# A change to a kernel

A Trainium2 kernel in raw Bass. Each change is traced through the code before it is run; then its result is given, and at the end why.

## The inputs

The reference program's inputs, by name, type and shape:

~~~text
x: float32 [32, 64, 256]
ctx_2048: float32 [32, 64, 256]
mask_BxS2_ik0: int32 [32, 64]
L0_attn_Wq: float32 [256, 256]
L0_attn_Wk: float32 [256, 256]
L0_attn_Wv: float32 [256, 256]
L0_attn_Wo: float32 [256, 256]
L0_xattn_Wq: float32 [256, 256]
L0_xattn_bq: float32 [256]
L0_xattn_Wk: float32 [256, 256]
L0_xattn_bk: float32 [256]
L0_xattn_Wv: float32 [256, 256]
L0_xattn_bv: float32 [256]
L0_xattn_Wo: float32 [256, 256]
L0_xattn_bo: float32 [256]
L0_xattn_ln_gamma: float32 [256]
L0_xattn_ln_beta: float32 [256]
L0_xattn_residual_scale: float32 []
L0_ffn_w_gate_up: float32 [2048, 256]
L0_ffn_w_down: float32 [256, 1024]
~~~

## The kernel

This version passes the check below. Parts that the changes do not touch are left out, as marked.

~~~python
from contextlib import ExitStack
import numpy as np
import concourse.bass as bass
from concourse import mybir
F32 = mybir.dt.float32
BF16 = mybir.dt.bfloat16
I32 = mybir.dt.int32
ALU = mybir.AluOpType
ACT = mybir.ActivationFunctionType
AX = mybir.AxisListType
P = 128
B, S, C = 32, 64, 256
NT = B * S // P
NB = P // S
CC = C // P
H, D = 16, 16
NP = H // 2
PC = NP // CC
VW = 2 * D + 2
F = 1024
FC = F // P
HALF = F // 2
BANK = 512
SCALE = 1.0 / float(np.sqrt(D))
CLIP = 50.0 / SCALE
BIG = 1e30
EPS = 1e-5
ROUND = 1.5 * 2.0 ** 23
QMAX = 127.0
RS_MAX = 0.3
def decoder_layer(nc, xs, ctxT, mask, wq1, wk1, wv1, wo1, wq2, wk2, wv2, wo2, bq, bk, bv, bo, gamma, beta, rscale,
                  wgu, wdn, out):
    ctx = ExitStack()
    with ctx:
        def sb(name, shape, dt=F32):
            return ctx.enter_context(nc.sbuf_tensor(name, shape, dt))
        def sem(name):
            return ctx.enter_context(nc.semaphore(name))
        w_sb = {n: sb(n, [P, CC, C]) for n in ("wq1", "wk1", "wv1", "wo1", "wq2", "wk2", "wv2", "wo2")}
# ... lines 40 to 48 left out
        ident, identb = sb("ident", [P, P]), sb("identb", [P, P], BF16)
# ... lines 50 to 54 left out
        xin, xres, xnA = sb("xin", [P, C]), sb("xres", [P, C]), sb("xnA", [P, C])
        x1, x1b, xnB = sb("x1", [P, C]), sb("x1b", [P, C]), sb("xnB", [P, C])
        x2, x2c, xnC, xrC = sb("x2", [P, C]), sb("x2c", [P, C]), sb("xnC", [P, C]), sb("xrC", [P, C])
        xqC = sb("xqC", [P, C], BF16)
        stats = {s: sb("stats" + s, [P, 6]) for s in "ABCD"}
        mv = {s: sb("mv" + s, [P, 2]) for s in "ABCD"}
        veps = {s: sb("veps" + s, [P, 1]) for s in "ABCD"}
        rstd = {s: sb("rstd" + s, [P, 1]) for s in "ABCD"}
        xnTA, xnTB, ctx_sb = sb("xnTA", [P, CC, P]), sb("xnTB", [P, CC, P]), sb("ctx_sb", [P, CC, P])
        xqT = sb("xqT", [P, CC, P], BF16)
        qT, kbd = sb("qT", [P, CC, NB, S]), sb("kbd", [P, CC, NB, 2, S])
        kT, qbd = sb("kT", [P, CC, NB, S]), sb("qbd", [P, CC, NB, 2, S])
        vA = sb("vA", [P, NB, NP, VW])
        vB = sb("vB", [P, NP, 2, NB, D + 1])
        negmax = sb("negmax", [P, H])
        sc = {s: sb("sc" + s, [P, PC, CC * P]) for s in "AB"}
        prob = {s: sb("prob" + s, [P, PC, CC * P]) for s in "AB"}
        probT = sb("probT", [P, PC, CC, NB, S])
        dsum = sb("dsum", [P, NP, 2])
        rsum = {s: sb("rsum" + s, [P, NP, 2]) for s in "AB"}
        onA, onB = sb("onA", [P, NP, 2, D]), sb("onB", [P, NB, NP, D])
        oT = {s: sb("oT" + s, [P, CC, P]) for s in "AB"}
        yD, uD = sb("yD", [P, C]), sb("uD", [P, C])
        amax, xmul, sx, sx2 = sb("amax", [P, 2]), sb("xmul", [P, 1]), sb("sx", [P, 2]), sb("sx2", [P, 3])
        th, hh, hr = sb("th", [P, F]), sb("hh", [P, F]), sb("hr", [P, F])
        hmax, hsc = sb("hmax", [P, 2]), sb("hsc", [P, 4])
        hq = sb("hq", [P, F], BF16)
        hT = sb("hT", [P, FC, P], BF16)
        fin = sb("fin", [P, C])
        psum = ctx.enter_context(nc.psum_tensor("psum", [P, 8 * BANK], F32))
        def bank(n, width=BANK):
            return psum[:, n * BANK:n * BANK + width]
        def bank16(n, width):
            return psum[:, n * BANK:(n + 1) * BANK].bitcast(BF16)[:, 0:width]
        def four_banks(n):
            return psum[:, n * BANK:(n + PC) * BANK].rearrange("p (r w) -> p r w", r=PC)[:, :, 0:CC * P]
        s_w = {n: sem("loaded_" + n) for n in ("wk2", "wv2", "wq1", "wk1", "wv1", "wo1", "wq2", "wo2", "wgu", "wdn")}
        s_small = sem("small_inputs_loaded")
        s_chain = sem("setup_chain_dve")
        s_pchain = sem("setup_chain_pool")
        s_const = sem("constants_built")
        s_par = sem("parameters_ready")
        s_wsum = sem("weight_sums_ready")
# ... lines 98 to 100 left out
        names = """x_loaded ctx_loaded xres_copied hi_copied x1b_ready x2_copied out_stored
            statsA statsB statsC statsD mvA mvB mvC mvD vepsA vepsB vepsC vepsD rstdA rstdB rstdC rstdD
            xnA_ready xnB_ready xnC_ready xn_t_A xn_t_B xq_t xnT_A_ready xnT_B_ready xqT_ready
            k2_done v2_done k2_ready v2_ready qk1_done qk1_ready v1_done v1_ready q2_done q2_ready
            smax_done negmax_ready sub_done stB_done p_t_0 p_t_1 pT0_ready pT1_ready clip_done expA_done expB_done
            pvA_done pvB_done dsum_ready rsumA_ready rsumB_ready onA_ready onB_ready o_t_A o_t_B oTA_ready oTB_ready
            yA_done yB_done x1_ready yD_ready uD_ready x2_ready amax_ready xclip_ready xrecip_ready xmul_ready sx_ready sx2_ready xr_ready xq_ready
            up0_done up1_done tanh0_done tanh1_done u0_done u1_done h0_done h1_done hs1_done hs2_done hs3_done
            hs4_done hk_ready hd_ready hr_done hq_done h_t hT_ready down_done fin_ready""".split()
        sems = {n: sem(n) for n in names}
        class Tiles:
            def __init__(self, eng, base):
                self.base = base
                self.kept = {} if isinstance(base, int) else {n: eng.to_reg(base + n) for n in range(CD, L + 2) if n}
            def count(self, tile_offset):
                if isinstance(self.base, int):
                    n = min(self.base + tile_offset + 1, NT)
                    return n if n > 0 else None
                return self.kept.get(tile_offset + 1, self.base)
        def need(eng, tiles, name, tile_offset):
            n = tiles.count(tile_offset)
            if n is not None:
                eng.wait_ge(sems[name], n)
        def settled(eng):
            eng.wait_ge(s_const, 1)
        L, A, KV, BB, CT, CD = 3, 2, 2, 1, 0, -1
        def live(base, stage):
            return True if not isinstance(base, int) else 0 <= base + stage < NT
        def is_first(base, stage):
            return isinstance(base, int) and base + stage == 0
        def rounds(eng, body, before_ffn=None):
            for i in range(-L, 2):
                if i == 0 and before_ffn:
                    before_ffn()
                body(i, Tiles(eng, i))
            with eng.Fori(2, NT - L) as i:
                body(i, Tiles(eng, i))
            for i in range(NT - L, NT + 1):
                body(i, Tiles(eng, i))
        block = ctx.enter_context(nc.Block())
        @block.sync
        def _(sp):
            sp.dma_start(xin[:], xs[0]).then_inc(sems["x_loaded"], 16)
            for n, src in (("wq1", wq1), ("wk1", wk1), ("wv1", wv1)):
                sp.dma_start(w_sb[n][:], src).then_inc(s_w[n], 16)
            sp.dma_start(ctx_sb[:], ctxT[0]).then_inc(sems["ctx_loaded"], 16)
            for n, src in (("wo1", wo1), ("wk2", wk2), ("wv2", wv2), ("wq2", wq2), ("wo2", wo2)):
                sp.dma_start(w_sb[n][:], src).then_inc(s_w[n], 16)
            def body(i, t):
                if live(i, L) and not is_first(i, L):
                    need(sp, t, "xnA_ready", A)
                    need(sp, t, "xres_copied", A)
                    sp.dma_start(xin[:], xs[i + L]).then_inc(sems["x_loaded"], 16)
                if live(i, CD):
                    need(sp, t, "fin_ready", CD)
                    sp.dma_start(out[i + CD], fin[:]).then_inc(sems["out_stored"], 16)
                if live(i, KV + 1) and not is_first(i, KV + 1):
                    need(sp, t, "v2_done", KV)
                    sp.dma_start(ctx_sb[:], ctxT[i + KV + 1]).then_inc(sems["ctx_loaded"], 16)
            rounds(sp, body)
            sp.wait_ge(sems["out_stored"], 16 * NT)
        @block.gpsimd
        def _(pool):
            done = [0]
            def step(ins):
                done[0] += 1
                ins.then_inc(s_pchain, 1)
                pool.wait_ge(s_pchain, done[0])
# ... lines 169 to 191 left out
            def rsqrt(t, s, stage):
                settled(pool)
                need(pool, t, "mv" + s, stage)
                pool.tensor_scalar(veps[s][:], mv[s][:, 1:2], EPS, None, ALU.add).then_inc(sems["veps" + s], 1)
                need(pool, t, "veps" + s, stage)
                pool.tensor_tensor(rstd[s][:], veps[s][:], nhalf[:], ALU.pow).then_inc(sems["rstd" + s], 1)
            def body(i, t):
                if live(i, A):
                    settled(pool)
                    need(pool, t, "xnA_ready", A)
                    need(pool, t, "x1_ready", A - 1)
                    pool.tensor_copy(xres[:], xin[:]).then_inc(sems["xres_copied"], 1)
                if live(i, BB):
                    if is_first(i, BB):
                        pool.wait_ge(s_par, 1)
                    need(pool, t, "x1_ready", BB)
                    need(pool, t, "x2_ready", BB - 1)
                    pool.tensor_tensor(x1b[:], x1[:], beta_sb[:], ALU.add).then_inc(sems["x1b_ready"], 1)
                    settled(pool)
                    need(pool, t, "clip_done", BB - 1)
                    pool.tensor_copy(hi_cur[:], hi_all[:, bass.ds(i + BB, 1)]).then_inc(sems["hi_copied"], 1)
                if live(i, CT):
                    settled(pool)
                    need(pool, t, "fin_ready", CT - 1)
                    need(pool, t, "x2_ready", CT)
                    pool.tensor_copy(x2c[:], x2[:]).then_inc(sems["x2_copied"], 1)
                if live(i, L):
                    rsqrt(t, "A", L)
                if live(i, A):
                    rsqrt(t, "B", A)
                if live(i, BB):
                    rsqrt(t, "D", BB)
                    rsqrt(t, "C", BB)
            rounds(pool, body)
        @block.scalar
        def _(act):
            for dst, src in ((bq_sb, bq), (bk_sb, bk), (bv_sb, bv), (bo_sb, bo), (gamma_sb, gamma), (beta_sb, beta),
                             (rs_in, rscale), (mask_sb, mask)):
                act.dma_start(dst[:], src).then_inc(s_small, 16)
            act.dma_start(wgu_f[:], wgu).then_inc(s_w["wgu"], 16)
            act.dma_start(wdn_f[:], wdn).then_inc(s_w["wdn"], 16)
            act.wait_ge(s_const, 1)
            act.wait_ge(s_par, 1)
            def body(i, t):
                if live(i, A):
                    need(act, t, "xn_t_A", A)
                    need(act, t, "v1_done", A - 1)
                    act.activation(xnTA[:], bank(2, C).rearrange("p (c t) -> p c t", c=CC), ACT.Copy)\
                       .then_inc(sems["xnT_A_ready"], 1)
                if live(i, CD):
                    need(act, t, "h1_done", CD)
                    need(act, t, "hs4_done", CD)
                    need(act, t, "hq_done", CD - 1)
                    act.activation(hr[:], hh[:], ACT.Identity, bias=roundc[:], scale=hsc[:, 2:3])\
                       .then_inc(sems["hr_done"], 1)
                if live(i, A):
                    need(act, t, "qk1_done", A)
                    need(act, t, "smax_done", A - 1)
                    act.activation(qT[:], bank(1)[:, 0:C].rearrange("p (c b q) -> p c b q", c=CC, b=NB), ACT.Copy)
                    for h in range(2):
                        last = act.activation(kbd[:, :, :, h, :],
                                              bank(1)[:, C:2 * C].rearrange("p (c b k) -> p c b k", c=CC, b=NB),
                                              ACT.Copy, scale=head[:, h:h + 1])
                    last.then_inc(sems["qk1_ready"], 1)
                if live(i, BB):
                    need(act, t, "xn_t_B", BB)
                    need(act, t, "q2_done", BB - 1)
                    act.activation(xnTB[:], bank(0, C).rearrange("p (c t) -> p c t", c=CC), ACT.Copy)\
                       .then_inc(sems["xnT_B_ready"], 1)
                if live(i, CD):
                    need(act, t, "h_t", CD)
                    need(act, t, "down_done", CD - 1)
                    act.activation(hT[:], bank16(7, F).rearrange("p (c t) -> p c t", c=FC), ACT.Copy)\
                       .then_inc(sems["hT_ready"], 1)
                if live(i, BB):
                    need(act, t, "q2_done", BB)
                    need(act, t, "stB_done", BB - 1)
                    for h in range(2):
                        for c in range(CC):
                            last = act.activation(qbd[:, c, :, h, :],
                                                  bank(5)[:, c * P:(c + 1) * P].rearrange("p (b q) -> p b q", b=NB),
                                                  ACT.Identity, bias=bqm[:, c, h:h + 1], scale=head[:, h:h + 1])
                    last.then_inc(sems["q2_ready"], 1)
                if live(i, CT):
                    need(act, t, "xq_t", CT)
                    need(act, t, "up1_done", CT - 1)
                    act.activation(xqT[:], bank16(7, C).rearrange("p (c t) -> p c t", c=CC), ACT.Copy)\
                       .then_inc(sems["xqT_ready"], 1)
                if live(i, A):
                    need(act, t, "sub_done", A)
                    need(act, t, "p_t_1", A - 1)
                    act.activation(prob["A"][:], sc["A"][:], ACT.Exp, scale=SCALE).then_inc(sems["expA_done"], 1)
                if live(i, CT):
                    need(act, t, "up0_done", CT)
                    need(act, t, "sx2_ready", CT)
                    need(act, t, "u0_done", CT - 1)
                    act.activation(th[:, 0:HALF], bank(0), ACT.Tanh, scale=sx2[:, 0:1]).then_inc(sems["tanh0_done"], 1)
                if live(i, BB):
                    need(act, t, "clip_done", BB)
                    need(act, t, "pvB_done", BB - 1)
                    act.activation(prob["B"][:], sc["B"][:], ACT.Exp, scale=SCALE).then_inc(sems["expB_done"], 1)
                if live(i, A):
                    need(act, t, "p_t_0", A)
                    need(act, t, "pvA_done", A - 1)
                    act.activation(probT[:, 0:2].rearrange("p r c b q -> p (r c b q)"), bank(4), ACT.Copy)\
                       .then_inc(sems["pT0_ready"], 1)
                if live(i, CT):
                    need(act, t, "up1_done", CT)
                    need(act, t, "u1_done", CT - 1)
                    act.activation(th[:, HALF:F], bank(2), ACT.Tanh, scale=sx2[:, 0:1]).then_inc(sems["tanh1_done"], 1)
                if live(i, BB):
                    need(act, t, "o_t_B", BB)
                    need(act, t, "yB_done", BB - 1)
                    act.activation(oT["B"][:].rearrange("p h (b q) -> p b h q", b=NB),
                                   bank(1, C).rearrange("p (b h q) -> p b h q", b=NB, h=2), ACT.Copy)\
                       .then_inc(sems["oTB_ready"], 1)
                if live(i, KV):
                    need(act, t, "k2_done", KV)
                    need(act, t, "stB_done", KV - 1)
                    for c in range(CC):
                        last = act.activation(kT[:, c, :, :],
                                              bank(0)[:, c * P:(c + 1) * P].rearrange("p (b k) -> p b k", b=NB),
                                              ACT.Identity, bias=bk_sb[:, c:c + 1])
                    last.then_inc(sems["k2_ready"], 1)
                if live(i, A):
                    need(act, t, "o_t_A", A)
                    need(act, t, "yA_done", A - 1)
                    act.activation(oT["A"][:], bank(4, C).rearrange("p (c t) -> p c t", c=CC), ACT.Copy)\
                       .then_inc(sems["oTA_ready"], 1)
            rounds(act, body)
        @block.tensor
        def _(pe):
            def project(dst, x, w, n0, n1):
                for c in range(CC):
                    last = pe.matmul(dst, x[:, c, :], w[:, c, n0:n1], start=(c == 0), stop=(c == CC - 1))
                return last
            def project_t(dst, x, w):
                for o in range(CC):
                    for c in range(CC):
                        last = pe.matmul(dst[:, o * P:(o + 1) * P], w[:, c, o * P:(o + 1) * P], x[:, c, :],
                                         start=(c == 0), stop=(c == CC - 1))
                return last
            def transposes(dst, src, n, idt):
                for c in range(n):
                    last = pe.transpose(dst[:, c * P:(c + 1) * P], src[:, c * P:(c + 1) * P], idt[:])
                return last
            def scores(bank0, rows_of, cols_of):
                for c in range(CC):
                    for n in range(PC):
                        r = 32 * n
                        for b in range(NB):
                            last = pe.matmul(bank(bank0 + n)[b * S:(b + 1) * S, c * P:(c + 1) * P],
                                             rows_of[r:r + 32, c, b, :], cols_of[r:r + 32, c, b, :, :],
                                             start=(bank0 > 0), stop=True, skip_group_check=True,
                                             tile_position=(r, b * S))
                return last
            pe.wait_ge(s_const, 1)
            def body(i, t):
                if live(i, A):
                    need(pe, t, "xnA_ready", A)
                    need(pe, t, "u1_done", CT - 1)
                    transposes(bank(2), xnA, CC, ident).then_inc(sems["xn_t_A"], 1)
                if live(i, A):
                    need(pe, t, "xnT_A_ready", A)
                    need(pe, t, "oTB_ready", BB - 1)
                    if is_first(i, A):
                        pe.wait_ge(s_w["wq1"], 16)
                        pe.wait_ge(s_w["wk1"], 16)
                        pe.wait_ge(s_w["wv1"], 16)
                    project_t(bank(1)[:, 0:C], xnTA, w_sb["wq1"])
                    project_t(bank(1)[:, C:2 * C], xnTA, w_sb["wk1"]).then_inc(sems["qk1_done"], 1)
                    need(pe, t, "oTA_ready", A - 1)
                    project(bank(4, C), xnTA, w_sb["wv1"], 0, C).then_inc(sems["v1_done"], 1)
                if live(i, BB):
                    need(pe, t, "xnB_ready", BB)
                    need(pe, t, "k2_ready", KV - 1)
                    transposes(bank(0), xnB, CC, ident).then_inc(sems["xn_t_B"], 1)
                if live(i, CD):
                    need(pe, t, "hq_done", CD)
                    need(pe, t, "v2_ready", KV - 1)
                    transposes(bank16(7, F), hq, FC, identb).then_inc(sems["h_t"], 1)
                if live(i, A):
                    need(pe, t, "qk1_ready", A)
                    need(pe, t, "xnT_B_ready", BB)
                    for n in range(PC):
                        pe.matmul(bank(n, CC * P), identb[:], causal_q[:], start=True, stop=False,
                                  skip_group_check=True)
                    scores(0, qT, kbd).then_inc(sems["smax_done"], 1)
                if live(i, CD):
                    need(pe, t, "hT_ready", CD)
                    need(pe, t, "x1_ready", A - 1)
                    for c in range(FC):
                        last = pe.matmul(bank(6, C), hT[:, c, :], wdn_q[:, c, :], start=(c == 0), stop=(c == FC - 1))
                    last.then_inc(sems["down_done"], 1)
                if live(i, BB):
                    need(pe, t, "xnT_B_ready", BB)
                    need(pe, t, "yD_ready", BB - 1)
                    if is_first(i, BB):
                        pe.wait_ge(s_w["wq2"], 16)
                    project_t(bank(5), xnTB, w_sb["wq2"]).then_inc(sems["q2_done"], 1)
                if live(i, CT):
                    need(pe, t, "xq_ready", CT)
                    need(pe, t, "hT_ready", CD)
                    transposes(bank16(7, C), xqC, CC, identb).then_inc(sems["xq_t"], 1)
                if live(i, BB):
                    need(pe, t, "q2_ready", BB)
                    need(pe, t, "k2_ready", BB)
                    need(pe, t, "v1_ready", A)
                    need(pe, t, "fin_ready", CD)
                    need(pe, t, "xqT_ready", CT)
                    scores(4, kT, qbd).then_inc(sems["stB_done"], 1)
                if live(i, CT):
                    if is_first(i, CT):
                        pe.wait_ge(s_wquant, 1)
                    need(pe, t, "xqT_ready", CT)
                    need(pe, t, "sub_done", A)
                    for g in range(2):
                        for n, f0 in ((2 * g, g * HALF), (1 + 2 * g, F + g * HALF)):
                            for c in range(CC):
                                last = pe.matmul(bank(n), xqT[:, c, :], wgu_q[:, c, f0:f0 + HALF],
                                                 start=(c == 0), stop=(c == CC - 1))
                        last.then_inc(sems[f"up{g}_done"], 1)
                if live(i, A):
                    need(pe, t, "expA_done", A)
                    need(pe, t, "clip_done", BB)
                    for g in range(2):
                        transposes(bank(4 + g), prob["A"][:, 2 * g:2 * g + 2].rearrange("p r w -> p (r w)"), 4, ident)\
                            .then_inc(sems[f"p_t_{g}"], 1)
                if live(i, BB):
                    need(pe, t, "expB_done", BB)
                    need(pe, t, "v2_ready", BB)
                    for n in range(NP):
                        for h in range(2):
                            last = pe.matmul(bank(6)[h * S:(h + 1) * S, n * VW:(n + 1) * VW],
                                             prob["B"][:, n % PC, (n // PC) * P + h * S:(n // PC) * P + (h + 1) * S],
                                             vB[:, n, h, :, :], start=True, stop=True, skip_group_check=True)
                    last.then_inc(sems["pvB_done"], 1)
                if live(i, A):
                    need(pe, t, "pT0_ready", A)
                    need(pe, t, "pT1_ready", A)
                    need(pe, t, "clip_done", BB)
                    for n in range(NP):
                        for b in range(NB):
                            last = pe.matmul(bank(7)[b * S:(b + 1) * S, n * VW:(n + 1) * VW],
                                             probT[:, n % PC, n // PC, b, :], vA[:, b, n, :],
                                             start=True, stop=True, skip_group_check=True)
                    last.then_inc(sems["pvA_done"], 1)
                if live(i, BB):
                    need(pe, t, "onB_ready", BB)
                    need(pe, t, "h0_done", CT)
                    transposes(bank(1), onB[:].rearrange("p b n d -> p (b n d)"), NB, ident)\
                        .then_inc(sems["o_t_B"], 1)
                if live(i, KV):
                    pe.wait_ge(sems["ctx_loaded"], 16 * (i + KV + 1))
                    if is_first(i, KV):
                        pe.wait_ge(s_w["wk2"], 16)
                        pe.wait_ge(s_w["wv2"], 16)
                    need(pe, t, "u0_done", CT)
                    project_t(bank(0), ctx_sb, w_sb["wk2"]).then_inc(sems["k2_done"], 1)
                if live(i, BB):
                    if is_first(i, BB):
                        pe.wait_ge(s_w["wo2"], 16)
                    need(pe, t, "oTB_ready", BB)
                    need(pe, t, "pT1_ready", A)
                    for h in range(2):
                        last = pe.matmul(bank(5, C), oT["B"][:, h, :],
                                         w_sb["wo2"][:, h, :], start=(h == 0), stop=(h == 1))
                    last.then_inc(sems["yB_done"], 1)
                if live(i, A):
                    need(pe, t, "onA_ready", A)
                    need(pe, t, "pT0_ready", A)
                    transposes(bank(4), onA[:].rearrange("p n h d -> p (n h d)"), CC, ident)\
                        .then_inc(sems["o_t_A"], 1)
                if live(i, KV):
                    need(pe, t, "onA_ready", A)
                    project(bank(7, C), ctx_sb, w_sb["wv2"], 0, C).then_inc(sems["v2_done"], 1)
                if live(i, A):
                    if is_first(i, A):
                        pe.wait_ge(s_w["wo1"], 16)
                    need(pe, t, "oTA_ready", A)
                    need(pe, t, "onB_ready", BB)
                    project(bank(6, C), oT["A"], w_sb["wo1"], 0, C).then_inc(sems["yA_done"], 1)
            def weight_totals():
                pe.wait_ge(s_wsum, 2)
                pe.matmul(bank(0)[:, 0:2], ones[:], wabs[:], start=True, stop=True).then_inc(s_wtot, 1)
                pe.wait_ge(s_wscale, 1)
                pe.wait_ge(s_wquant, 1)
            rounds(pe, body, weight_totals)
        @block.vector
        def _(dve):
            done = [0]
            def step(ins):
                done[0] += 1
                ins.then_inc(s_chain, 1)
                dve.wait_ge(s_chain, done[0])
            def stats_of(s, x):
                dve.bn_stats(stats[s][:], x[:]).then_inc(sems["stats" + s], 1)
            def moments(t, s, stage):
                settled(dve)
                need(dve, t, "stats" + s, stage)
                dve.bn_aggr(mv[s][:], stats[s][:]).then_inc(sems["mv" + s], 1)
            def normalise(t, s, stage, xn, x, name):
                need(dve, t, "mv" + s, stage)
                need(dve, t, "rstd" + s, stage)
                dve.tensor_scalar(xn[:], x[:], mv[s][:, 0:1], rstd[s][:], ALU.subtract, ALU.mult)\
                   .then_inc(sems[name], 1)
            def values_A():
                for b in range(NB):
                    for h in range(2):
                        v = bank(4, C)[b * S:(b + 1) * S, :].rearrange("p (n h d) -> p n h d", n=NP, h=2)
                        last = dve.tensor_copy(vA[h * S:(h + 1) * S, b, :, h * D:(h + 1) * D], v[:, :, h, :])
                last.then_inc(sems["v1_ready"], 1)
            def values_B():
                for b in range(NB):
                    last = dve.tensor_tensor(vB[b * S:(b + 1) * S, :, :, b, 0:D].rearrange("p n h d -> p (n h) d"),
                                             bank(7, C)[b * S:(b + 1) * S, :].rearrange("p (h d) -> p h d", d=D),
                                             bv_sb[b * S:(b + 1) * S, :].rearrange("p (h d) -> p h d", d=D), ALU.add)
                last.then_inc(sems["v2_ready"], 1)
            def mix_A(t):
                o = bank(7, NP * VW).rearrange("p (n w) -> p n w", w=VW)
                need(dve, t, "pvA_done", A)
                dve.reciprocal(rsum["A"][:], o[:, :, 2 * D:VW]).then_inc(sems["rsumA_ready"], 1)
                need(dve, t, "rsumA_ready", A)
                need(dve, t, "o_t_A", A - 1)
                dve.tensor_tensor(onA[:], o[:, :, 0:2 * D].rearrange("p n (h d) -> p n h d", h=2),
                                  rsum["A"][:].unsqueeze(3).broadcast_to([P, NP, 2, D]), ALU.mult)\
                   .then_inc(sems["onA_ready"], 1)
            def mix_B(t):
                o = bank(6, NP * VW).rearrange("p (n b w) -> p n b w", b=NB, w=D + 1)
                need(dve, t, "pvB_done", BB)
                dve.tensor_scalar(dsum[:], o[:, :, :, D], 1.0 + 1e-8, None, ALU.mult).then_inc(sems["dsum_ready"], 1)
                need(dve, t, "dsum_ready", BB)
                dve.reciprocal(rsum["B"][:], dsum[:]).then_inc(sems["rsumB_ready"], 1)
                need(dve, t, "rsumB_ready", BB)
                need(dve, t, "o_t_B", BB - 1)
                dve.tensor_tensor(onB[:].rearrange("p b n d -> p n b d"), o[:, :, :, 0:D],
                                  rsum["B"][:].unsqueeze(3).broadcast_to([P, NP, NB, D]), ALU.mult)\
                   .then_inc(sems["onB_ready"], 1)
            def gate(t, g, bank_a, bank_b):
                h = hh[:, g * HALF:(g + 1) * HALF]
                need(dve, t, f"tanh{g}_done", CT)
                need(dve, t, "hr_done", CT - 1)
                dve.scalar_tensor_tensor(h, th[:, g * HALF:(g + 1) * HALF], 1.0, bank(bank_a), ALU.add, ALU.mult)\
                   .then_inc(sems[f"u{g}_done"], 1)
                need(dve, t, f"u{g}_done", CT)
                dve.tensor_tensor(h, h, bank(bank_b), ALU.mult).then_inc(sems[f"h{g}_done"], 1)
            def body(i, t):
                if live(i, CD):
                    need(dve, t, "hr_done", CD)
                    need(dve, t, "h_t", CD - 1)
                    dve.tensor_scalar(hq[:], hr[:], ROUND, QMAX, ALU.subtract, ALU.min).then_inc(sems["hq_done"], 1)
                if live(i, CT):
                    normalise(t, "C", CT, xnC, x2, "xnC_ready")
                    need(dve, t, "xnC_ready", CT)
                    dve.tensor_reduce(amax[:, 0:1], xnC[:], AX.X, ALU.max, apply_absolute_value=True)\
                       .then_inc(sems["amax_ready"], 1)
                    need(dve, t, "amax_ready", CT)
# ... lines 549 to 555 left out
                    need(dve, t, "sx_ready", CT)
                    dve.tensor_scalar(sx2[:, 0:1], sx[:, 0:1], 0.5, None, ALU.mult).then_inc(sems["sx2_ready"], 1)
                    need(dve, t, "xmul_ready", CT)
                    dve.tensor_scalar(xrC[:], xnC[:], sx[:, 1:2], ROUND, ALU.mult, ALU.add)\
                       .then_inc(sems["xr_ready"], 1)
                    need(dve, t, "xr_ready", CT)
                    need(dve, t, "xq_t", CT - 1)
                    dve.tensor_scalar(xqC[:], xrC[:], ROUND, QMAX, ALU.subtract, ALU.min).then_inc(sems["xq_ready"], 1)
                if live(i, A):
                    need(dve, t, "v1_done", A)
                    need(dve, t, "pvA_done", A - 1)
                    values_A()
                if live(i, A):
                    need(dve, t, "smax_done", A)
                    scA = four_banks(0).rearrange("p r (m k) -> p r m k", k=S)
                    dve.tensor_reduce(negmax[:].rearrange("p (r m) -> p r m", r=PC), scA, AX.X, ALU.max,
                                      negate=True).then_inc(sems["negmax_ready"], 1)
                    need(dve, t, "negmax_ready", A)
                    need(dve, t, "expA_done", A - 1)
                    nm = negmax[:].rearrange("p (r m) -> p r m", r=PC).unsqueeze(3).broadcast_to([P, PC, H // PC, S])
                    dve.tensor_tensor(sc["A"][:].rearrange("p r (m k) -> p r m k", k=S), scA, nm, ALU.add)\
                       .then_inc(sems["sub_done"], 1)
                if live(i, CD):
                    need(dve, t, "down_done", CD)
                    need(dve, t, "hd_ready", CD)
                    need(dve, t, "x2_copied", CD)
                    if not is_first(i, CD):
                        dve.wait_ge(sems["out_stored"], 16 * (i + CD))
                    dve.scalar_tensor_tensor(fin[:], bank(6, C), hsc[:, 3:4], x2c[:], ALU.mult, ALU.add)\
                       .then_inc(sems["fin_ready"], 1)
                if live(i, BB):
                    need(dve, t, "stB_done", BB)
                    need(dve, t, "hi_copied", BB)
                    need(dve, t, "expB_done", BB - 1)
                    dve.tensor_scalar(sc["B"][:], four_banks(4), -CLIP, hi_cur[:], ALU.max, ALU.min)\
                       .then_inc(sems["clip_done"], 1)
                if live(i, L):
                    dve.wait_ge(sems["x_loaded"], 16 * (i + L + 1))
                    stats_of("A", xin)
                    moments(t, "A", L)
                if live(i, CT):
                    gate(t, 0, 0, 1)
                if live(i, A):
                    need(dve, t, "p_t_1", A)
                    need(dve, t, "pvA_done", A - 1)
                    dve.tensor_copy(probT[:, 2:4].rearrange("p r c b q -> p (r c b q)"), bank(5))\
                       .then_inc(sems["pT1_ready"], 1)
# ... lines 603 to 608 left out
                if live(i, L):
                    need(dve, t, "xn_t_A", L - 1)
                    normalise(t, "A", L, xnA, xin, "xnA_ready")
                if live(i, CT):
                    need(dve, t, "h0_done", CT)
# ... lines 614 to 618 left out
                if live(i, BB):
                    need(dve, t, "yB_done", BB)
                    dve.scalar_tensor_tensor(yD[:], bank(5, C), rs_sb[:], bors[:], ALU.mult, ALU.add)\
                       .then_inc(sems["yD_ready"], 1)
                if live(i, CT):
                    need(dve, t, "hk_ready", CT)
# ... lines 625 to 627 left out
                if live(i, A):
                    need(dve, t, "yA_done", A)
                    need(dve, t, "xres_copied", A)
                    need(dve, t, "x1b_ready", A - 1)
                    dve.tensor_tensor(x1[:], bank(6, C), xres[:], ALU.add).then_inc(sems["x1_ready"], 1)
                if live(i, CT):
                    need(dve, t, "hs2_done", CT)
# ... lines 635 to 683 left out
            def quantise_weights():
                for n, (w, name) in enumerate(((wgu_f, "wgu"), (wdn_f, "wdn"))):
                    dve.wait_ge(s_w[name], 16)
                    dve.tensor_reduce(wabs[:, n:n + 1], w[:], AX.XY, ALU.add, apply_absolute_value=True)\
                       .then_inc(s_wsum, 1)
                dve.wait_ge(s_wtot, 1)
                for n, size in enumerate((2 * F * C, F * C)):
                    last = dve.tensor_scalar(wscale[:, n:n + 1], bank(0)[:, n:n + 1], 1.0 / size, EPS,
                                             ALU.mult, ALU.max)
                last.then_inc(s_wscale, 1)
                dve.wait_ge(s_wscale, 1)
                step(dve.reciprocal(wrecip[:], wscale[:]))
# ... lines 696 to 702 left out
def kernel(**inputs):
# ... lines 704 to 708 left out
    def rows(a):
        return a.reshape(NT, P, C)
    def turned(w):
        return w.T.reshape(w.shape[1] // P, P, w.shape[0]).transpose(1, 0, 2)
    def column(b):
        return b.reshape(CC, P).T
    def spread(b, n):
        return _np.broadcast_to(b.reshape(1, n), (P, n))
    def by_head(w):
        return w.T.reshape(NP, 2, D, C).transpose(0, 2, 1, 3).reshape(P, 2, C)
# ... lines 719 to 734 left out
    for name, a in arrays.items():
        a = _np.ascontiguousarray(a)
        feeds[f"in_{name}"] = a
        args.append(nc.dram_tensor(f"in_{name}", a.shape, _mybir.dt.from_np(a.dtype), kind="ExternalInput").ap())
    args.append(nc.dram_tensor("out_0", (NT, P, C), _mybir.dt.float32, kind="ExternalOutput").ap())
# ... lines 740 to 743 left out
~~~

## The check

Each version is built for the chip and then run in the instruction-level simulator with its race detector on. The run must end, and the outputs must be finite and agree with the reference within bounds. A version can fail by a data race, a semaphore race, a deadlock, NaN or inf, wrong values, a read of memory that it has not written, or a refusal by the build. The simulator fills memory that was never written with NaN and refuses most reads of bytes that still belong to an earlier tile. The race detector takes semaphore waits and drains, with what follows from them, as order. Queue order serves between TensorE's matmuls and transposes, except in the row-tile case below; on another engine it does not order a compute instruction's write after an earlier compute instruction's read, whatever the distance. It also counts as data races, when nothing orders them, two engines on one PSUM bank and 32-partition quadrant, reads included; two matmuls from different row tiles of one tiling mode into one bank and quadrant; and two Pool instructions in which different Q7 cores both read or both write the same 16 partitions, the cores being counted from each operand's start partition. A wait on an engine's compute instruction covers its earlier compute instructions. Most reads of SBUF or PSUM bytes last written under another tensor's name are refused, padding included.

## Change 1, to the kernel above

~~~diff
--- before.py
+++ after.py
@@ -84,8 +84,8 @@
         psum = ctx.enter_context(nc.psum_tensor("psum", [P, 8 * BANK], F32))
         def bank(n, width=BANK):
             return psum[:, n * BANK:n * BANK + width]
-        def bank16(n, width):
-            return psum[:, n * BANK:(n + 1) * BANK].bitcast(BF16)[:, 0:width]
+        def bank16(n, width, first=0):
+            return psum[:, n * BANK:(n + 1) * BANK].bitcast(BF16)[:, first:first + width]
         def four_banks(n):
             return psum[:, n * BANK:(n + PC) * BANK].rearrange("p (r w) -> p r w", r=PC)[:, :, 0:CC * P]
         s_w = {n: sem("loaded_" + n) for n in ("wk2", "wv2", "wq1", "wk1", "wv1", "wo1", "wq2", "wo2", "wgu", "wdn")}
@@ -233,11 +233,6 @@
             act.wait_ge(s_const, 1)
             act.wait_ge(s_par, 1)
             def body(i, t):
-                if live(i, A):
-                    need(act, t, "xn_t_A", A)
-                    need(act, t, "v1_done", A - 1)
-                    act.activation(xnTA[:], bank(2, C).rearrange("p (c t) -> p c t", c=CC), ACT.Copy)\
-                       .then_inc(sems["xnT_A_ready"], 1)
                 if live(i, CD):
                     need(act, t, "h1_done", CD)
                     need(act, t, "hs4_done", CD)
@@ -256,7 +251,7 @@
                 if live(i, BB):
                     need(act, t, "xn_t_B", BB)
                     need(act, t, "q2_done", BB - 1)
-                    act.activation(xnTB[:], bank(0, C).rearrange("p (c t) -> p c t", c=CC), ACT.Copy)\
+                    act.activation(xnTB[:], bank(7, C).rearrange("p (c t) -> p c t", c=CC), ACT.Copy)\
                        .then_inc(sems["xnT_B_ready"], 1)
                 if live(i, CD):
                     need(act, t, "h_t", CD)
@@ -275,7 +270,7 @@
                 if live(i, CT):
                     need(act, t, "xq_t", CT)
                     need(act, t, "up1_done", CT - 1)
-                    act.activation(xqT[:], bank16(7, C).rearrange("p (c t) -> p c t", c=CC), ACT.Copy)\
+                    act.activation(xqT[:], bank16(6, C, 2 * C).rearrange("p (c t) -> p c t", c=CC), ACT.Copy)\
                        .then_inc(sems["xqT_ready"], 1)
                 if live(i, A):
                     need(act, t, "sub_done", A)
@@ -318,6 +313,11 @@
                     need(act, t, "yA_done", A - 1)
                     act.activation(oT["A"][:], bank(4, C).rearrange("p (c t) -> p c t", c=CC), ACT.Copy)\
                        .then_inc(sems["oTA_ready"], 1)
+                if live(i, L):
+                    need(act, t, "xn_t_A", L)
+                    need(act, t, "v1_done", L - 1)
+                    act.activation(xnTA[:], bank(2, C).rearrange("p (c t) -> p c t", c=CC), ACT.Copy)\
+                       .then_inc(sems["xnT_A_ready"], 1)
             rounds(act, body)
         @block.tensor
         def _(pe):
@@ -335,22 +335,17 @@
                 for c in range(n):
                     last = pe.transpose(dst[:, c * P:(c + 1) * P], src[:, c * P:(c + 1) * P], idt[:])
                 return last
-            def scores(bank0, rows_of, cols_of):
-                for c in range(CC):
-                    for n in range(PC):
-                        r = 32 * n
-                        for b in range(NB):
-                            last = pe.matmul(bank(bank0 + n)[b * S:(b + 1) * S, c * P:(c + 1) * P],
-                                             rows_of[r:r + 32, c, b, :], cols_of[r:r + 32, c, b, :, :],
-                                             start=(bank0 > 0), stop=True, skip_group_check=True,
-                                             tile_position=(r, b * S))
+            def scores(bank0, rows_of, cols_of, c):
+                for n in range(PC):
+                    r = 32 * n
+                    for b in range(NB):
+                        last = pe.matmul(bank(bank0 + n)[b * S:(b + 1) * S, c * P:(c + 1) * P],
+                                         rows_of[r:r + 32, c, b, :], cols_of[r:r + 32, c, b, :, :],
+                                         start=(bank0 > 0), stop=True, skip_group_check=True,
+                                         tile_position=(r, b * S))
                 return last
             pe.wait_ge(s_const, 1)
             def body(i, t):
-                if live(i, A):
-                    need(pe, t, "xnA_ready", A)
-                    need(pe, t, "u1_done", CT - 1)
-                    transposes(bank(2), xnA, CC, ident).then_inc(sems["xn_t_A"], 1)
                 if live(i, A):
                     need(pe, t, "xnT_A_ready", A)
                     need(pe, t, "oTB_ready", BB - 1)
@@ -360,46 +355,50 @@
                         pe.wait_ge(s_w["wv1"], 16)
                     project_t(bank(1)[:, 0:C], xnTA, w_sb["wq1"])
                     project_t(bank(1)[:, C:2 * C], xnTA, w_sb["wk1"]).then_inc(sems["qk1_done"], 1)
+                if live(i, BB):
+                    need(pe, t, "xnB_ready", BB)
+                    need(pe, t, "v2_ready", KV - 1)
+                    transposes(bank(7), xnB, CC, ident).then_inc(sems["xn_t_B"], 1)
+                if live(i, A):
                     need(pe, t, "oTA_ready", A - 1)
                     project(bank(4, C), xnTA, w_sb["wv1"], 0, C).then_inc(sems["v1_done"], 1)
-                if live(i, BB):
-                    need(pe, t, "xnB_ready", BB)
+                    need(pe, t, "qk1_ready", A)
                     need(pe, t, "k2_ready", KV - 1)
-                    transposes(bank(0), xnB, CC, ident).then_inc(sems["xn_t_B"], 1)
-                if live(i, CD):
-                    need(pe, t, "hq_done", CD)
-                    need(pe, t, "v2_ready", KV - 1)
-                    transposes(bank16(7, F), hq, FC, identb).then_inc(sems["h_t"], 1)
-                if live(i, A):
-                    need(pe, t, "qk1_ready", A)
-                    need(pe, t, "xnT_B_ready", BB)
                     for n in range(PC):
                         pe.matmul(bank(n, CC * P), identb[:], causal_q[:], start=True, stop=False,
                                   skip_group_check=True)
-                    scores(0, qT, kbd).then_inc(sems["smax_done"], 1)
+                    scores(0, qT, kbd, 0)
+                if live(i, BB):
+                    need(pe, t, "xnT_B_ready", BB)
+                    need(pe, t, "yD_ready", BB - 1)
+                    if is_first(i, BB):
+                        pe.wait_ge(s_w["wq2"], 16)
+                    project_t(bank(5), xnTB, w_sb["wq2"]).then_inc(sems["q2_done"], 1)
+                if live(i, CD):
+                    need(pe, t, "hq_done", CD)
+                    need(pe, t, "xnT_B_ready", BB)
+                    transposes(bank16(7, F), hq, FC, identb).then_inc(sems["h_t"], 1)
+                if live(i, A):
+                    scores(0, qT, kbd, 1).then_inc(sems["smax_done"], 1)
                 if live(i, CD):
                     need(pe, t, "hT_ready", CD)
                     need(pe, t, "x1_ready", A - 1)
                     for c in range(FC):
                         last = pe.matmul(bank(6, C), hT[:, c, :], wdn_q[:, c, :], start=(c == 0), stop=(c == FC - 1))
                     last.then_inc(sems["down_done"], 1)
-                if live(i, BB):
-                    need(pe, t, "xnT_B_ready", BB)
-                    need(pe, t, "yD_ready", BB - 1)
-                    if is_first(i, BB):
-                        pe.wait_ge(s_w["wq2"], 16)
-                    project_t(bank(5), xnTB, w_sb["wq2"]).then_inc(sems["q2_done"], 1)
                 if live(i, CT):
                     need(pe, t, "xq_ready", CT)
-                    need(pe, t, "hT_ready", CD)
-                    transposes(bank16(7, C), xqC, CC, identb).then_inc(sems["xq_t"], 1)
+                    need(pe, t, "x1_ready", A - 1)
+                    transposes(bank16(6, C, 2 * C), xqC, CC, identb).then_inc(sems["xq_t"], 1)
                 if live(i, BB):
                     need(pe, t, "q2_ready", BB)
                     need(pe, t, "k2_ready", BB)
                     need(pe, t, "v1_ready", A)
                     need(pe, t, "fin_ready", CD)
                     need(pe, t, "xqT_ready", CT)
-                    scores(4, kT, qbd).then_inc(sems["stB_done"], 1)
+                    need(pe, t, "hT_ready", CD)
+                    scores(4, kT, qbd, 0)
+                    scores(4, kT, qbd, 1).then_inc(sems["stB_done"], 1)
                 if live(i, CT):
                     if is_first(i, CT):
                         pe.wait_ge(s_wquant, 1)
@@ -465,6 +464,10 @@
                 if live(i, KV):
                     need(pe, t, "onA_ready", A)
                     project(bank(7, C), ctx_sb, w_sb["wv2"], 0, C).then_inc(sems["v2_done"], 1)
+                if live(i, L):
+                    need(pe, t, "xnA_ready", L)
+                    need(pe, t, "u1_done", CT)
+                    transposes(bank(2), xnA, CC, ident).then_inc(sems["xn_t_A"], 1)
                 if live(i, A):
                     if is_first(i, A):
                         pe.wait_ge(s_w["wo1"], 16)
@@ -527,6 +530,7 @@
                 dve.tensor_tensor(onB[:].rearrange("p b n d -> p n b d"), o[:, :, :, 0:D],
                                   rsum["B"][:].unsqueeze(3).broadcast_to([P, NP, NB, D]), ALU.mult)\
                    .then_inc(sems["onB_ready"], 1)
+            scA = four_banks(0).rearrange("p r (m k) -> p r m k", k=S)
             def gate(t, g, bank_a, bank_b):
                 h = hh[:, g * HALF:(g + 1) * HALF]
                 need(dve, t, f"tanh{g}_done", CT)
@@ -536,6 +540,10 @@
                 need(dve, t, f"u{g}_done", CT)
                 dve.tensor_tensor(h, h, bank(bank_b), ALU.mult).then_inc(sems[f"h{g}_done"], 1)
             def body(i, t):
+                if live(i, A):
+                    need(dve, t, "v1_done", A)
+                    need(dve, t, "pvA_done", A - 1)
+                    values_A()
                 if live(i, CD):
                     need(dve, t, "hr_done", CD)
                     need(dve, t, "h_t", CD - 1)
@@ -562,19 +570,9 @@
                     need(dve, t, "xq_t", CT - 1)
                     dve.tensor_scalar(xqC[:], xrC[:], ROUND, QMAX, ALU.subtract, ALU.min).then_inc(sems["xq_ready"], 1)
                 if live(i, A):
-                    need(dve, t, "v1_done", A)
-                    need(dve, t, "pvA_done", A - 1)
-                    values_A()
-                if live(i, A):
                     need(dve, t, "smax_done", A)
-                    scA = four_banks(0).rearrange("p r (m k) -> p r m k", k=S)
                     dve.tensor_reduce(negmax[:].rearrange("p (r m) -> p r m", r=PC), scA, AX.X, ALU.max,
                                       negate=True).then_inc(sems["negmax_ready"], 1)
-                    need(dve, t, "negmax_ready", A)
-                    need(dve, t, "expA_done", A - 1)
-                    nm = negmax[:].rearrange("p (r m) -> p r m", r=PC).unsqueeze(3).broadcast_to([P, PC, H // PC, S])
-                    dve.tensor_tensor(sc["A"][:].rearrange("p r (m k) -> p r m k", k=S), scA, nm, ALU.add)\
-                       .then_inc(sems["sub_done"], 1)
                 if live(i, CD):
                     need(dve, t, "down_done", CD)
                     need(dve, t, "hd_ready", CD)
@@ -583,6 +581,12 @@
                         dve.wait_ge(sems["out_stored"], 16 * (i + CD))
                     dve.scalar_tensor_tensor(fin[:], bank(6, C), hsc[:, 3:4], x2c[:], ALU.mult, ALU.add)\
                        .then_inc(sems["fin_ready"], 1)
+                if live(i, A):
+                    need(dve, t, "negmax_ready", A)
+                    need(dve, t, "expA_done", A - 1)
+                    nm = negmax[:].rearrange("p (r m) -> p r m", r=PC).unsqueeze(3).broadcast_to([P, PC, H // PC, S])
+                    dve.tensor_tensor(sc["A"][:].rearrange("p r (m k) -> p r m k", k=S), scA, nm, ALU.add)\
+                       .then_inc(sems["sub_done"], 1)
                 if live(i, BB):
                     need(dve, t, "stB_done", BB)
                     need(dve, t, "hi_copied", BB)
~~~

### Trace

1. Hunks in order.
 - `bank16` gains `first`, a bf16 column offset.
 - ACT: the `xnTA` copy moves from first in the round at stage A to last at stage L. The `xnTB` copy reads bank 7 instead of 0. The `xqT` copy reads bank 6, bf16 columns 512 to 767, instead of bank 7.
 - PE: `scores` takes one `c`. The `xnA` transposes (bank 2) move to late in the round at stage L. The `xnB` transposes go to bank 7, before the v1 projection. The causal matmuls and scores c=0 precede q2; the `hq` transposes (bank 7) sit between; scores c=1 follow. The `xqC` transposes go to bank 6.
 - DVE: `values_A` goes first in the round; `scA` is hoisted; the subtraction moves behind `fin`.

2. Counts. In round i the stage-s wait has value i+s+1. `xn_t_A` is now incremented at stage L: round -3 gives 1. The ACT copy waits `xn_t_A` at L, so 1 in round -3, and `v1_done` at L-1, so 0 there (no wait). PE consumes `xnT_A_ready` at A, 1 in round -2. For registers in the loop, `kept` holds base + n for n in range(-1, 5) without 0, and offset L gives n=4, offset L-1 gives 3, CT gives 1. All are kept. `live(i, L)` holds through i = NT-L-1 = 12; tile 15 is last. The tail rounds from i = 13 skip it, and `live(i, A)` at i = 13 still uses tile 15.

3. Does `xnA` production precede its new transpose? DVE `normalise(t, "A", L, ...)` waits `xn_t_A` at L-1, incremented by PE in the previous round. PE in this round waits `xnA_ready` at L, behind DVE's same-round `gate` 0. PE also waits `u1_done` at CT: DVE `gate` 1, probably in the left-out lines 603 to 608. It reads bank 2 in `u1` and bank 3 in `h1`. The new transposes write bank 2. `u1_done` orders after DVE's read of `bank(2)`, if gate 1 uses banks 2 and 3 as `tanh1` reading `bank(2)` indicates; ACT's tanh1 precedes u1. Closed.

4. Bank 2 next writer: the causal matmul for n=2 in the next round. The ACT read into `xnTA` is covered by PE's `need xnT_A_ready, A` at the round start. Bank 3's `h1` read must precede the causal matmul for n=3. Formerly `x1_ready`/`xnT_B_ready` stood there, with `u1_done` only at the `xnA` transpose. Now PE waits `qk1_ready` at A. ACT's `qk1_ready` instruction comes after `hr`, which waits `h1_done` at CD, the previous round's CT. Its increment covers earlier ACT work and its waits. In round i, `h1_done` at CD equals i, tile i-1. So bank 3 is free. Closed by `need(act, t, "h1_done", CD)`.

5. Bank 0: the causal matmul for n=0 and then scores. Earlier use is k2 (KV), read by ACT into `kT`; PE waits `k2_ready` at KV-1. In round i that is i+2, incremented last round at KV. Closed. Bank 1: q/k reads by ACT are covered by `qk1_ready`. ACT's `oT["B"]` read of bank 1 is covered by `oTB_ready` at BB-1 before `project_t`. Closed.

6. The `xnB` transposes to bank 7 wait `v2_ready` at KV-1, last round's DVE read by `values_B`. Was `xnT_B` on bank 7 preceded by other readers: pvA, read by `mix_A`? PE's v2 projection waited `onA_ready` already. Closed. ACT reads bank 7, then the `hq` transposes wait `xnT_B_ready` at BB. Where CD is live and BB is not, the tail rounds (i = 15, 16): `need` clips to NT, already reached. At i=16, BB's last increment was at i=14; closed. ACT reads bank 7 into `hT` before pvA writes bank 7: the new text waits `hT_ready` at CD before scores B and, as in the passing order, in down. pvA comes after down on PE, so closed.

7. When is `xnB` ready? `xnB` (BB) is normalised on DVE in lines left out, in the previous round if `rsqrt(t,"B",A)` is guidance: Pool computes B at A. The trailing body lines are left out, but the name stage is consumed at BB and Pool's B runs at A, hence DVE produces it at round end. Overwriting `xnB` next waits there on `xn_t_B`, unseen, unchanged, and PE increments it at the same stage. Closed as far as printed.

8. ACT order against PE order, for deadlock. ACT: hr, qk1, xnTB, hT, q2, xqT, exp A. PE: q/k, xnB transposes, v1, (qk1_ready) causal, scores c0, q2, hq transposes, scores c1, down, xq, scores B. The ACT `hr` wait on `hs4_done` is last round's DVE. `hq_done` at CD: DVE now runs `values_A` first, waiting `v1_done` at A. PE does v1 before the `hq` transposes; v1 waits `oTA_ready` at A-1, which ACT issued last round before the new xnTA copy. Closed. DVE `hq` waits `hr_done`; ACT `hr` waits nothing of this round. Closed. PE's q2 waits `xnT_B_ready`, ACT's third; it waits `xn_t_B`, already issued. Then `hT` and q2 on ACT: `h_t` comes after q2_done on PE and neither needs ACT's q2 first. `xq_ready` on DVE comes before the `smax_done` wait. Closed.

9. End of round: PE order is yB, o_t_A, v2, xnA transposes, yA. ACT ends k2, oTA, xnTA. PE's transposes wait `xnA_ready` at L; DVE's `normalise A` comes before `yD` and `x1`, and waits Pool's `rstdA`. Pool in round i: `xres` copy, which waits `xnA_ready` at A (previous round) and `x1_ready` at A-1; then x1b, `x2_copied` waiting `fin_ready` at CT-1 and `x2_ready` at CT (previous round); then rsqrt A. `clip_done` at BB-1 is past. DVE's `normalise A` needs this. `u1_done` at CT precedes yA in DVE's order: `gate` 1 sits before the `yB_done` wait. Does yA depend on ACT's xnTA copy? `yA` waits `oTA_ready`, issued before it. `v1_done` at L-1 is this round's A, early. Closed.

10. `xnTA` overwrite: ACT waits `v1_done` at L-1, i+3, this round's v1 of stage A, the last reader of `xnTA`. Closed. The `xin` reload waits `xres_copied` and `xnA_ready` at A, unchanged.

11. Bank 6 carries three uses: down (fp32 columns 0 to 255), xq (bf16 columns 512 to 767, bytes 1024 to 1535), then scores B n=2. DVE's `fin` reads `bank(6, C)` after `down_done`. The `xqC` transposes on PE are issued right after down and write the same bank and all four quadrants, with waits only `xq_ready` at CT and `x1_ready` at A-1. Does anything order `fin`'s read against them? DVE's `fin` follows `smax_done` and `down_done`; PE's xq transposes follow `down_done` with no wait on `fin_ready`. `need(pe, t, "fin_ready", CD)` comes later, before scores B. ACT's read of `xqT` from bank 6 follows `xq_t`, likewise unordered against `fin`.

12. Could an indirect order exist? For xq before fin: `fin` waits `down_done`, `hd_ready`, `x2_copied`, `out_stored`. The down increment sits before the transposes on PE, so `down_done` does not cover them. `smax_done` is earlier still. `hd_ready` at CD is an earlier DVE/Pool matter; `x2_copied` depends on Pool, which waits `fin_ready` at CT-1 for the next tile, not on `xq_t`. DVE's `xq_t` wait is at CT-1, last round. For fin before xq: `xq_ready` is incremented before `fin` on DVE. So no order either way. Skill page on PSUM: two engines on one bank and quadrant collide even at disjoint columns. The check names that as a data race. It first arises when both CD and CT are live: i=1 (CD tile 0, CT tile 1), in every round after it.

13. The accumulate bits: the 2-byte transposes clear the whole bank's bits, per the PSUM page, but down has stopped; data stays. Scores B start anew. At column 512 the word is aligned and counts are even, so values stay right. Bank 4 at v1 and bank 5 at q2 keep their waits (`oTA_ready`, `yD_ready`). Scores B with c split issue the same sequence.

14. Scores A split: between c=0 and c=1 PE runs q2 and the `hq` transposes on banks 5 and 7, not 0 to 3. The has_written bits of banks 0 to 3 are untouched. Row tiles land in different banks. Closed. `sub` delayed behind `fin`: `sub_done` is awaited by PE before the gate-up matmuls, after scores B waits `fin_ready`, which no longer waits `sub`. Closed.

15. Weighing: the waits appear acyclic on the printed lines, and values look unaffected. The bank 6 pair, PE transposes and ACT copy against DVE's `fin` read, has nothing between them from round 1 onward on every schedule. The forecast is that the race detector reports a data race there.

Verdict before the run: it fails with a data race (chance of passing: 6 in 100).

### Result

The version failed with a data race.

~~~text
PsumBankConflict: PSUM bank conflict (core 0): DVE READ(psum) and the earlier PE WRITE(psum) both use PSUM bank 6, partitions 0-31, and nothing orders them: the earlier instruction is PE instruction #349 and engine DVE is only synchronized with PE instructions through #347.
Prior Instruction I-1169 :  PE Matmult out=[dt.bfloat16@psum_set+6784:[[8192, 128], [1, 128]]] in=[dt.bfloat16@identb_set:[[128, 128], [1, 128]], dt.bfloat16@xqC_set+128:[[256, 128], [1, 128]]] start_tensor_calc=True stop_tensor_calc=True is_transpose=True tile_size=(128, 128) tile_position=(0, 0)  update:S[xq_t]++1
Current Instruction I-2099 : DVE TensorScalarPtr wait:S[x2_copied]>=1 out=[dt.float32@fin_set:[[256, 128], [1, 256]]] in=[dt.float32@psum_set+3072:[[4096, 128], [1, 256]], dt.float32@hsc_set+3:[[4, 128], [1, 1]], dt.float32@x2c_set:[[256, 128], [1, 256]]] op0=AluOpType.mult reverse0=False op1=AluOpType.add reverse1=False apply_transpose=False is_tensor_scalar_addr=False is_scalar_tensor_tensor=True is_tensor_tensor_scan=False negate_second_output=False  update:S[fin_ready]++1
~~~

## Trying a fix

Steps 11 and 12 found this fault. PE #349 is the second `xqC` transpose; its offset 6784 is bank 6, bf16 column 640. DVE's I-2099 is `fin`, reading from 3072, bank 6, synchronized only through #347. The transposes must wait for `fin_ready` at CD.

~~~diff
--- before.py
+++ after.py
@@ -390,4 +390,5 @@
                     need(pe, t, "xq_ready", CT)
                     need(pe, t, "x1_ready", A - 1)
+                    need(pe, t, "fin_ready", CD)
                     transposes(bank16(6, C, 2 * C), xqC, CC, identb).then_inc(sems["xq_t"], 1)
                 if live(i, BB):
~~~

The wait puts `fin`'s read before both transposes, and through `xq_t` before ACT's copy. `fin` needs only `smax_done`, `down_done` and earlier results, all issued ahead of the wait, and its `xq_t` wait is for the previous tile, so no cycle appears. Offset CD gives no count in round 0 and the base register in the loop. A later fault, perhaps against a left-out line, remains the main risk. Chance of passing: 88 in 100.

The patched version passed the check.

The run confirms that the added `fin_ready` wait cures the bank 6 race and that the check finds no cycle; the patched version was not run on a chip. The bank move stays. Given up is the overlap of the `xqC` transposes with `fin`'s read. Where CT is live, the later `fin_ready` wait before `scores(4, ...)` is now redundant. The forecast's "earlier results" guesses at left-out lines for `hd_ready`. Its "`xq_t` wait" is not one of `fin`'s own: it stands before DVE's `xqC` write, and DVE passes it, like the `smax_done` wait, before it reaches `fin`.

## Why change 1 failed

The rule is that two engines may not use one PSUM bank and 32-partition quadrant unordered, reads included; the check states it. Before the change `fin` read bank 6 while the `xqC` transposes wrote bank 7 behind `hT_ready` at CD, so the pair never shared a bank.

A chip can be harmed: the PSUM page of the Trainium skill measures a TensorE write against a VectorE read of one bank and quadrant, disjoint columns included, as error 1004 with wrong data when they overlap. Whether they overlap here is not run.

The trace in hindsight. The forecast before the first run was right. Steps 11 and 12 decided it.

Step 11, "Bank 6 carries three uses": `pvB` (`bank(6)[h * S:(h + 1) * S, ...]`) and yA (`project(bank(6, C), oT["A"], ...)`) write it too, so five. Step 12, "in every round after it": rounds run to 16, where CT is not live, so the pair meets in rounds 1 to 15; step 15's "from round 1 onward" has the same slip. Step 4, "Formerly `x1_ready`/`xnT_B_ready` stood there": `x1_ready` stood before the down matmuls, behind scores A; before the causal matmuls stood `xnT_B_ready` and, already then, `qk1_ready`.

Steps 3, 7, 8 and 9 lean on left-out lines for gate 1, `xnB` and `hs4_done`; step 12 guesses at `hd_ready`. The patched version, which keeps the stage moves, the split scores and the move to bank 6, passed, and that settles their doubts about order for the simulator.

To carry over. When a PSUM result moves to another bank, list every access, read or write, that another engine makes to that bank in the same 32-partition quadrants, and check that waits order it against the result's new write, and likewise against the read of the result, even where the columns are disjoint. A semaphore on the matmul before the new write does not cover that write.
